# A change to a kernel

A Trainium2 kernel in Tile for eight cores. Each change is traced through the code before it is run; then its result is given, and at the end why.

## The inputs

From the reference program:

~~~python
kernel_name = 'mk_adj_ffn_d1_adj_r2_495cfe'
_drawn_inputs = setup_float32
def setup_float32(seed: int=0):
    np.random.seed(seed)
    _w = jnp.asarray
    def _rec_inputs():
        import jax
        import jax.numpy as jnp
        _gk = jax.random.key(0)
        x = 4.136e-05 + 0.9999 * jax.random.normal(jax.random.fold_in(_gk, 1), (2048, 256), jnp.float32)
        _a = jax.random.bernoulli(jax.random.fold_in(_gk, 2), 0.00195312, (2048, 2048))
        _a = jnp.logical_or(_a, jnp.swapaxes(_a, -1, -2))
        _af = _a.astype(jnp.float32)
        adj = _af
        return (x, adj)
    x, adj = _rec_inputs()
    def _L0_gnn_setup():
        import jax, jax.numpy as jnp
        import numpy as np
        N = 8192
        D_IN = 256
        D_OUT = 256
        AVG_DEG = 32.0
        key = jax.random.key(0)
        k1, k2, k3, k4 = jax.random.split(key, 4)
        p = AVG_DEG / N
        adjacency = (jax.random.uniform(k1, (N, N)) < p).astype(jnp.float32)
        adjacency = jnp.maximum(adjacency, adjacency.T)
        node_degree = jnp.sum(adjacency, axis=1, keepdims=True) + 1.0
        x = jax.random.normal(k2, (N, D_IN), dtype=jnp.float32)
        W = jax.random.normal(k3, (D_IN, D_OUT), dtype=jnp.float32) * (1.0 / np.sqrt(D_IN))
        b = jax.random.normal(k4, (D_OUT,), dtype=jnp.float32) * 0.01
        return {'x': x, 'adjacency': adjacency, 'node_degree': node_degree, 'W': W, 'b': b}
    _L0_gnn_all = _L0_gnn_setup()
    _L0_gnn_in = {k: v for k, v in _L0_gnn_all.items() if k in ('W', 'b')}
    del _L0_gnn_all
    def _L0_ffn_setup():
        import jax, jax.numpy as jnp
        import numpy as np
        E = 8
        K = 1
        D = 256
        I = 1024
        B, T = (2, 1024)
        key = jax.random.key(0)
        ks = jax.random.split(key, 7)
        s = 0.02
        x = jax.random.normal(ks[0], (B, T, D), jnp.float32)
        gate_w = jax.random.normal(ks[1], (E, D), jnp.float32) * s
        w1 = jax.random.normal(ks[2], (E, I, D), jnp.float32) * s
        w2 = jax.random.normal(ks[3], (E, D, I), jnp.float32) * s
        w3 = jax.random.normal(ks[4], (E, I, D), jnp.float32) * s
        sw1 = jax.random.normal(ks[5], (I, D), jnp.float32) * s
        sw2 = jax.random.normal(ks[6], (D, I), jnp.float32) * s
        return {'x': x, 'gate_w': gate_w, 'w1': w1, 'w2': w2, 'w3': w3, 'sw1': sw1, 'sw2': sw2}
    _L0_ffn_all = _L0_ffn_setup()
    _L0_ffn_in = {k: v for k, v in _L0_ffn_all.items() if k in ('gate_w', 'w1', 'w2', 'w3', 'sw1', 'sw2')}
    del _L0_ffn_all
    return {'x': x, 'adj': adj, 'L0_gnn_W': _L0_gnn_in['W'], 'L0_gnn_b': _L0_gnn_in['b'], 'L0_ffn_gate_w': _L0_ffn_in['gate_w'], 'L0_ffn_w1': _L0_ffn_in['w1'], 'L0_ffn_w2': _L0_ffn_in['w2'], 'L0_ffn_w3': _L0_ffn_in['w3'], 'L0_ffn_sw1': _L0_ffn_in['sw1'], 'L0_ffn_sw2': _L0_ffn_in['sw2']}
def setup_float32(seed=0):
    import zlib
    import numpy as np
    out = dict(_drawn_inputs(seed))
    spreads = {}
    factors = {'L0_gnn_b': 8.0}
    for name, (base, spread) in spreads.items():
        noise = np.random.default_rng([zlib.crc32(name.encode()), seed]).standard_normal(out[name].shape)
        drawn = base * np.exp(spread * noise) if base else spread * noise
        out[name] = jnp.asarray(drawn.astype(out[name].dtype))
    for name, factor in factors.items():
        out[name] = (out[name] * factor).astype(out[name].dtype)
    return out
def setup_inputs():
    return {k: jnp.asarray(v).astype(jnp.bfloat16) for k, v in setup_float32(0).items()}
~~~

## The kernel

This version passes the check below.

~~~python
import concourse.bass as bass
import concourse.tile as tile
from concourse import mybir
from concourse.replica_groups import get_cc_xor_peer_info
BF = mybir.dt.bfloat16
F16 = mybir.dt.float16
F32 = mybir.dt.float32
U32 = mybir.dt.uint32
I32 = mybir.dt.int32
ALU = mybir.AluOpType
ACT = mybir.ActivationFunctionType
ENG = mybir.EngineType
AX = mybir.AxisListType
GROUPS = [list(range(8))]
CORES = ("core_a", "core_b", "hbm")
E, D, I, CAP = 8, 256, 1024, 64
NS = E * CAP
EPS = 1e-5
GATHER = (0, 1, 2, 13)
LIM = (32, 64)
def input_shard_spec():
    return {
        "x": (CORES, None),
        "adj": (CORES, None),
        "L0_ffn_sw1": (CORES, None),
        "L0_ffn_sw2": (None, CORES),
    }
def kernel(tc, ins, outs):
    with (
        tc.sbuf_pool(name="cst", bufs=1) as cst,
        tc.sbuf_pool(name="wk", bufs=1) as wk,
        tc.sbuf_pool(name="rot", bufs=3) as rot,
        tc.tile_pool(name="dram", bufs=1, space=bass.MemoryType.DRAM) as dram,
        tc.psum_pool(name="ptr", bufs=3) as ptr,
        tc.psum_pool(name="pmm", bufs=5) as pmm,
        tc.manual_schedule(engines={ENG.PE, ENG.Activation, ENG.DVE, ENG.Pool, ENG.SP}),
    ):
        body(tc, ins, outs[0], cst, wk, rot, ptr, pmm, dram)
def body(tc, ins, out, cst, wk, rot, ptr, pmm, dram):
    nc = tc.nc
    V, A, P, G = nc.vector, nc.scalar, nc.tensor, nc.gpsimd
    def after(inst, other, why):
        tc.add_manual_dep(inst.ins, other.ins.name,
                          mybir.DependencyInfo(mybir.DependencyClass.Sync, mybir.DependencyReason.DATA), reason=why)
    yg = [wk.tile([128, 8, 128], BF, name=f"yg{r}{k}") for r in range(2) for k in range(2)]
    swg = [wk.tile([128, 8, 256], BF, name=f"swg{k}") for k in range(2)]
    recv = wk.tile([128, E, 2 * CAP], BF, name="recv")
    yr = [wk.tile([128, 1 + (c == 0), D], BF, name=f"yr{c}") for c in range(3)]
    ev = [wk.tile([128, 7, D], BF, name=f"ev{r}") for r in range(2)]
    shared = [t[:] for t in (*yg, *swg, recv, *yr, *ev)]
    with tc.collective(replica_groups=GROUPS, shared_outs=shared, sems=14) as cc:
        steps(tc, nc, ins, out, cst, wk, rot, ptr, pmm, dram, cc, yg, swg, recv, yr, ev, V, A, P, G, after)
def steps(tc, nc, ins, out, cst, wk, rot, ptr, pmm, dram, cc, yg, swg, recv, yr, ev, V, A, P, G, after):
    A.preload_act_table(ACT.Sqrt)
    xo = wk.tile([128, 2, D], BF, name="xo")
    nc.sync.dma_start(out=xo[:], in_=ins["x"].rearrange("(r p) d -> p r d", p=128))
    Wsb = cst.tile([128, 2, D], BF, name="Wsb")
    nc.sync.dma_start(out=Wsb[:], in_=ins["L0_gnn_W"].rearrange("(k p) n -> p k n", p=128))
    adjn = wk.tile([128, 2, 2048], BF, name="adjn")
    av = ins["adj"].rearrange("(r p) j -> p r j", p=128)
    gw = cst.tile([8, D], BF, name="gw")
    bB = cst.tile([128, D], BF, name="bB")
    gc = cst.tile([128, D], BF, name="gc")
    G.memset(gc[:], 0.0)
    for q in range(4):
        nc.sync.dma_start(out=adjn[:, :, 512 * q:512 * q + 512], in_=av[:, :, 512 * q:512 * q + 512])
    nc.sync.dma_start(out=bB[:], in_=ins["L0_gnn_b"][:].unsqueeze(0).to_broadcast([128, D]))
    nc.sync.dma_start(out=gw[:], in_=ins["L0_ffn_gate_w"][:, :])
    me = nc.sync.partition_id()
    ident = cst.tile([128, 128], BF, name="ident")
    ones = cst.tile([128, 128], BF, name="ones")
    tri = cst.tile([128, 128], BF, name="tri")
    neg = cst.tile([128, 128], BF, name="neg")
    epst = cst.tile([128, 1], F32, name="epst")
    V.memset(ones[:], 1.0)
    V.memset(neg[:], -1.0)
    V.memset(epst[:], EPS)
    G.affine_select(out=ident[:], in_=ones[:], compare_op=ALU.is_equal, fill=0.0, base=0,
                    pattern=[[-1, 128]], channel_multiplier=1)
    G.affine_select(out=tri[:], in_=ones[:], compare_op=ALU.is_gt, fill=0.0, base=0,
                    pattern=[[1, 128]], channel_multiplier=-1)
    key = cst.tile([128, 4, E, 16], F16, name="key")
    G.iota(key[:], pattern=[[16, 4], [256, E], [1, 16]], base=0, channel_multiplier=0,
           allow_small_or_imprecise_dtypes=True)
    io8 = cst.tile([128, 2, E], U32, name="io8")
    G.iota(io8[:], pattern=[[0, 2], [1, E]], base=0, channel_multiplier=0)
    key8 = cst.tile([128, E], BF, name="key8")
    G.iota(key8[:], pattern=[[2, E]], base=0, channel_multiplier=0, allow_small_or_imprecise_dtypes=True)
    kp = cst.tile([128, 4], F32, name="kp")
    G.iota(kp[:], pattern=[[16, 4]], base=0, channel_multiplier=1, allow_small_or_imprecise_dtypes=True)
    p16 = cst.tile([128, 4], I32, name="p16")
    G.iota(p16[:], pattern=[[0, 4]], base=0, channel_multiplier=1)
    mhalf = cst.tile([128, 2], F32, name="mhalf")
    G.memset(mhalf[:], -0.5)
    def stats(src, name):
        st = rot.tile([128, 2, 6], F32, name=name + "_st")
        mv = rot.tile([128, 2, 2], F32, name=name + "_mv")
        for k in range(2):
            V.bn_stats(out=st[:, k, :], in_=src[:, k, :])
        for k in range(2):
            V.bn_aggr(out=mv[:, k, :], in_=st[:, k, :])
        return mv
    adjT = wk.tile([128, 16, 256], BF, name="adjT")
    def adj_chunk(q):
        pt = ptr.tile([128, 4, 256], BF, name="pt")
        for k in range(4):
            j = 4 * q + k
            for r in range(2):
                P.transpose(pt[:, k, 128 * r:128 * r + 128], adjn[:, r, 128 * j:128 * j + 128], ident[:])
        (A.copy if q % 2 else V.tensor_copy)(out=adjT[:, 4 * q:4 * q + 4, :], in_=pt[:])
    def keep_warm(n):
        w = ptr.tile([128, 4, 128], F32, name="pt")
        P.matmul(w[:, 0:n], lhsT=ones[:], rhs=ones[:].unsqueeze(1).to_broadcast([128, n, 128]), start=True, stop=True)
    for _ in range(4):
        keep_warm(4)
    xT = wk.tile([128, 2, 2, 128], BF, name="xT")
    pt = ptr.tile([128, 2, 2, 128], BF, name="pt")
    for r in range(2):
        for m in range(2):
            P.transpose(pt[:, r, m, :], xo[:, r, 128 * m:128 * m + 128], ident[:])
    ncs = pmm.tile([128, D], F32, name="mm")
    for k in range(2):
        P.matmul(ncs[:], lhsT=neg[:], rhs=Wsb[:, k, :], start=k == 0, stop=k == 1)
    for r in range(2):
        A.copy(out=xT[:, r], in_=pt[:, r])
    mvx = stats(xo, "lno")
    ncb = wk.tile([128, D], F32, name="ncb")
    V.tensor_copy(out=ncb[:], in_=ncs[:])
    rsx = wk.tile([128, 2], F32, name="rsx")
    A.activation(rsx[:], mvx[:, :, 1], ACT.Sqrt, bias=epst[:])
    yo = [wk.tile([128, D], BF, name=f"yo{r}") for r in range(2)]
    yc = wk.tile([128, 2, D], F32, name="yc")
    yps = [pmm.tile([128, D], F32, name="mm") for r in range(2)]
    V.reciprocal(out=rsx[:], in_=rsx[:])
    held = []
    for r in range(2):
        for m in range(2):
            P.matmul(yps[r][:], lhsT=xT[:, r, m, :], rhs=Wsb[:, m, :], start=m == 0, stop=m == 1)
        for c in (slice(0, 128), slice(128, 256)) if r == 0 else (slice(0, 256),):
            V.scalar_tensor_tensor(out=yc[:, r, c], in0=ncb[:, c], scalar=mvx[:, r, 0:1], in1=yps[r][:, c],
                                   op0=ALU.mult, op1=ALU.add)
            held.append(A.mul(out=yo[r][:, c], in_=yc[:, r, c], mul=rsx[:, r:r + 1]))
    for k in range(4):
        inc = cc.remote_dma_broadcast_einops(yg[k][:], yo[k // 2][:, 128 * (k % 2):128 * (k % 2) + 128],
                                             remote_sem=cc.sems[GATHER[k]], repeat="R p f -> S p R f")
        cc.wait_inc(cc.sems[GATHER[k]], inc, acquire=[yg[k][:]])
    swo = [wk.tile([128, 256], BF, name=f"swo{k}") for k in range(2)]
    after(nc.sync.dma_start(out=swo[0][:], in_=ins["L0_ffn_sw1"][:, :]), held[1], "behind the gather")
    after(nc.sync.dma_start(out=swo[1][:].rearrange("p (k i) -> p k i", k=2),
                            in_=ins["L0_ffn_sw2"].rearrange("(k p) i -> p k i", p=128)), held[2], "behind the gather")
    w1n = wk.tile([128, 8, D], BF, name="w1n")
    w3n = wk.tile([128, 8, D], BF, name="w3n")
    w2n = wk.tile([128, 2, I], BF, name="w2n")
    mine = bass.ds(me, 1)
    for t, src in ((w1n, ins["L0_ffn_w1"][mine, :, :].rearrange("e (t p) d -> p (e t) d", p=128)),
                   (w3n, ins["L0_ffn_w3"][mine, :, :].rearrange("e (t p) d -> p (e t) d", p=128)),
                   (w2n, ins["L0_ffn_w2"][mine, :, :].rearrange("e (t p) i -> p (e t) i", p=128))):
        after(nc.sync.dma_start(out=t[:], in_=src), held[2], "weights behind the gather")
    gm = cst.tile([8, 1], F32, name="gm")
    gj = cst.tile([8, D], F32, name="gj")
    gT = cst.tile([128, 2, 8], BF, name="gT")
    gps = [pmm.tile([128, D], F32, name="mm") for r in range(2)]
    adj_chunk(0)
    adj_chunk(1)
    adj_chunk(2)
    for r in range(2):
        P.matmul(gps[r][:], lhsT=ident[:], rhs=yo[r][:], start=True, stop=False)
    adj_chunk(3)
    swT = wk.tile([128, 2, 256], BF, name="swT")
    def sw_turn():
        pt = ptr.tile([128, 2, 256], BF, name="pt")
        for k in range(2):
            for m in range(2):
                P.transpose(pt[:, k, 128 * m:128 * m + 128], swo[k][:, 128 * m:128 * m + 128], ident[:])
        A.copy(out=swT[:], in_=pt[:])
    def sw_gather(k):
        inc = cc.remote_dma_broadcast_einops(swg[k][:], swT[:, k, :], remote_sem=cc.sems[3 + 9 * k],
                                             repeat="R p f -> S p R f")
        cc.wait_inc(cc.sems[3 + 9 * k], inc, acquire=[swg[k][:]])
    deg = wk.tile([128, 2], F32, name="deg")
    rdeg = wk.tile([128, 2], F32, name="rdeg")
    junk = wk.tile([128, 2048], BF, name="junk")
    dg1 = wk.tile([128, 128], BF, name="dg1")
    yb = [wk.tile([128, D], BF, name=f"yb{r}") for r in range(2)]
    for r in range(2):
        G.tensor_tensor(out=yb[r][:], in0=yo[r][:], in1=bB[:], op=ALU.add)
    for r in range(2):
        V.tensor_scalar(out=junk[:], in0=adjn[:, r, :], scalar1=0.0, scalar2=0.0, op0=ALU.not_equal,
                        op1=ALU.add, accum_out=deg[:, r:r + 1])
        V.tensor_scalar(out=deg[:, r:r + 1], in0=deg[:, r:r + 1], scalar1=1.0, scalar2=None, op0=ALU.max)
        if r == 0:
            V.reciprocal(out=rdeg[:, r:r + 1], in_=deg[:, r:r + 1])
    V.tensor_scalar(out=dg1[:], in0=ident[:], scalar1=deg[:, 1:2], scalar2=None, op0=ALU.mult)
    V.reciprocal(out=rdeg[:, 1:2], in_=deg[:, 1:2])
    w1T = wk.tile([128, 2, I], BF, name="w1T")
    w3T = wk.tile([128, 2, I], BF, name="w3T")
    w2T = wk.tile([128, 8, D], BF, name="w2T")
    def w_turn(pt, w, k, half):
        for t in range(4):
            P.transpose(pt[:, 128 * t:128 * t + 128], (w1n, w3n)[w][:, 4 * half + t, 128 * k:128 * k + 128], ident[:])
    def w_up(w, k, half):
        pt = ptr.tile([128, 512], BF, name="pt")
        w_turn(pt, w, k, half)
        A.copy(out=(w1T, w3T)[w][:, k, 512 * half:512 * half + 512], in_=pt[:])
    def w_up_both(w, half):
        pt = pmm.tile([128, 2, 512], BF, name="mm")
        for k in range(2):
            w_turn(pt[:, k], w, k, half)
        return dict(out=(w1T, w3T)[w][:, :, 512 * half:512 * half + 512], in_=pt[:])
    def w_down(q, eng=A.copy):
        pt = ptr.tile([128, 2, D], BF, name="pt")
        for t in range(2):
            for k in range(2):
                i = 2 * q + t
                P.transpose(pt[:, t, 128 * k:128 * k + 128], w2n[:, k, 128 * i:128 * i + 128], ident[:])
        eng(out=w2T[:, 2 * q:2 * q + 2, :], in_=pt[:])
    ru = wk.tile([128, 2, D], BF, name="ru")
    x1 = wk.tile([128, 2, D], BF, name="x1")
    st = wk.tile([128, 2, 6], F32, name="lnh_st")
    mvh = wk.tile([128, 2, 2], F32, name="lnh_mv")
    x1T = wk.tile([128, 2, 2, 128], BF, name="x1T")
    rsh = wk.tile([128, 2], F32, name="rsh")
    vh = wk.tile([128, 2], F32, name="vh")
    nmr = wk.tile([128, 1], F32, name="nmr")
    lgs = wk.tile([128, 2, 8], F32, name="lgs")
    mx = wk.tile([128, 2, 8], F32, name="mx")
    ix = wk.tile([128, 2, 8], U32, name="ix")
    oh = wk.tile([128, 2, 8], BF, name="oh")
    slot = wk.tile([128, 2], F32, name="slot")
    ck = wk.tile([128, 2, 8], F32, name="ck")
    h = wk.tile([128, 2, D], BF, name="h")
    hT = wk.tile([128, 2, 256], BF, name="hT")
    S = [wk.tile([128, LIM[r] // 16, E, 16], BF, name=f"S{r}") for r in range(2)]
    def neighbours(r, k):
        for s in range(8):
            P.matmul(gps[r][:, 128 * k:128 * k + 128], lhsT=adjT[:, 2 * s + 1, 128 * r:128 * r + 128],
                     rhs=yg[2 + k][:, s, :], start=False, stop=s == 7 and k == 1 and r == 0)
    def first_half():
        for k, half in ((0, range(6)), (1, range(6)), (0, (6, 7)), (1, (6, 7))):
            for s in half:
                for r in range(2):
                    P.matmul(gps[r][:, 128 * k:128 * k + 128], lhsT=adjT[:, 2 * s, 128 * r:128 * r + 128],
                             rhs=yg[k][:, s, :], start=False, stop=False)
    def x1_turn(r):
        pt = ptr.tile([128, 2, 128], BF, name="pt")
        for m in range(2):
            P.transpose(pt[:, m, :], x1[:, r, 128 * m:128 * m + 128], ident[:])
        A.copy(out=x1T[:, r], in_=pt[:])
    gate = pmm.tile([128, 4, 8], F32, name="mm")
    lg, cn = gate[:, 0:2], gate[:, 2:4]
    def logits(r):
        for m in range(2):
            P.matmul(lg[:, r, :], lhsT=x1T[:, r, m, :], rhs=gT[:, m, :], start=m == 0, stop=m == 1)
    def counts(r):
        P.matmul(cn[:, r, :], lhsT=ones[:], rhs=key8[:], start=True, stop=False)
        if r:
            P.matmul(cn[:, r, :], lhsT=ones[:], rhs=oh[:, 0, :], start=False, stop=False)
        P.matmul(cn[:, r, :], lhsT=tri[:], rhs=oh[:, r, :], start=False, stop=True)
    def pick(r):
        V.scalar_tensor_tensor(out=ck[:, r, :], in0=cn[:, r, :], scalar=1.0, in1=oh[:, r, :], op0=ALU.mult,
                               op1=ALU.mult, accum_out=slot[:, r:r + 1])
    def spread(r):
        V.tensor_scalar(out=S[r][:], in0=key[:, :LIM[r] // 16], scalar1=slot[:, r:r + 1], scalar2=None,
                        op0=ALU.is_equal)
    def variance(r):
        V.tensor_scalar(out=vh[:, r:r + 1], in0=mvh[:, r, 1:2], scalar1=EPS, scalar2=None, op0=ALU.add)
        G.tensor_tensor(out=rsh[:, r:r + 1], in0=vh[:, r:r + 1], in1=mhalf[:, 0:1], op=ALU.pow)
    def onehot(r):
        V.tensor_tensor(out=oh[:, r, :], in0=io8[:, r, :], in1=ix[:, r, 0:1].to_broadcast([128, 8]), op=ALU.is_equal)
    first_half()
    A.preload_act_table(ACT.Gelu)
    A.activation(gj[:], gw[:], ACT.Identity, scale=-1.0 / D, accum_out=gm[:])
    A.activation(gc[0:8, :], gw[:], ACT.Identity, bias=gm[:])
    for r in range(2):
        for k in range(2):
            neighbours(r, k)
    P.matmul(gps[1][:], lhsT=dg1[:], rhs=yb[1][:], start=False, stop=True)
    V.scalar_tensor_tensor(out=ru[:, 0, :], in0=gps[0][:], scalar=rdeg[:, 0:1], in1=yb[0][:], op0=ALU.mult, op1=ALU.add)
    V.scalar_tensor_tensor(out=x1[:, 0, :], in0=ru[:, 0, :], scalar=0.0, in1=xo[:, 0, :], op0=ALU.max, op1=ALU.add)
    A.activation(ru[:, 1, :], gps[1][:], ACT.Relu, scale=rdeg[:, 1:2])
    V.bn_stats(out=st[:, 0, :], in_=x1[:, 0, :])
    V.bn_aggr(out=mvh[:, 0, :], in_=st[:, 0, :])
    variance(0)
    V.tensor_add(out=x1[:, 1, :], in0=ru[:, 1, :], in1=xo[:, 1, :])
    V.bn_stats(out=st[:, 1, :], in_=x1[:, 1, :])
    x1_turn(0)
    pt = ptr.tile([128, 2, 128], BF, name="pt")
    for m in range(2):
        P.transpose(pt[:, m, :], gc[:, 128 * m:128 * m + 128], ident[:])
    A.copy(out=gT[:], in_=pt[:, :, 0:8])
    sw_turn()
    sw_gather(0)
    later_a = w_up_both(0, 1)
    logits(0)
    x1_turn(1)
    w_up(0, 0, 0)
    w_up(0, 1, 0)
    V.tensor_copy(out=lgs[:, 0, :], in_=lg[:, 0, :])
    V.bn_aggr(out=mvh[:, 1, :], in_=st[:, 1, :])
    V.max(out=mx[:, 0, :], in_=lgs[:, 0, :])
    variance(1)
    G.tensor_scalar(out=h[:, 1, 0:128], in0=x1[:, 1, 0:128], scalar1=mvh[:, 1, 0:1], scalar2=rsh[:, 1:2],
                    op0=ALU.subtract, op1=ALU.mult)
    V.max_index(out=ix[:, 0, :], in_max=mx[:, 0, :], in_values=lgs[:, 0, :])
    logits(1)
    V.tensor_copy(out=lgs[:, 1, :], in_=lg[:, 1, :])
    onehot(0)
    V.max(out=mx[:, 1, :], in_=lgs[:, 1, :])
    later_b = w_up_both(1, 1)
    counts(0)
    V.tensor_scalar(out=h[:, 0, :], in0=x1[:, 0, :], scalar1=mvh[:, 0, 0:1], scalar2=rsh[:, 0:1],
                    op0=ALU.subtract, op1=ALU.mult)
    V.max_index(out=ix[:, 1, :], in_max=mx[:, 1, :], in_values=lgs[:, 1, :])
    V.scalar_tensor_tensor(out=nmr[:], in0=mvh[:, 1, 0:1], scalar=-1.0, in1=rsh[:, 1:2], op0=ALU.mult, op1=ALU.mult)
    A.activation(h[:, 1, 128:256], x1[:, 1, 128:256], ACT.Identity, bias=nmr[:], scale=rsh[:, 1:2])
    pick(0)
    onehot(1)
    later_c = w_up_both(1, 0)
    counts(1)
    spread(0)
    pick(1)
    spread(1)
    slotk = wk.tile([128, 2], F16, name="slotk")
    V.tensor_copy(out=slotk[:], in_=slot[:])
    slots = dram.tile([2, 128], F16, name="slots")
    slotB = wk.tile([128, 2, 128], F16, name="slotB")
    nc.sync.dma_start(out=slots[:].rearrange("r p -> p r"), in_=slotk[:])
    nc.sync.dma_start(out=slotB[:], in_=slots[:].unsqueeze(0).to_broadcast([128, 2, 128]))
    send = wk.tile([128, E, 2, CAP], BF, name="send")
    def dispatch(m, r, a, b):
        P.matmul(sp[m][:, a:b], lhsT=h[:, r, 128 * m:128 * m + 128], rhs=S[r][:, a:b], start=r == 0 or a > 0, stop=r == 1)
    pt = ptr.tile([128, 2, 256], BF, name="pt")
    for r in range(2):
        for m in range(2):
            P.transpose(pt[:, m, 128 * r:128 * r + 128], h[:, r, 128 * m:128 * m + 128], ident[:])
    A.copy(out=hT[:], in_=pt[:])
    sp = [pmm.tile([128, 4, E, 16], F32, name="mm") for m in range(2)]
    for m in range(2):
        dispatch(m, 0, 0, 2)
    for m in range(2):
        dispatch(m, 1, 0, 2)
        dispatch(m, 1, 2, 4)
    for m in range(2):
        (V.tensor_copy, A.copy)[m](out=send[:, :, m, :].rearrange("p e (t l) -> p t e l", l=16), in_=sp[m][:])
    rv, sv = recv[:], send[:].rearrange("p e m c -> p e (m c)")
    inc = cc.remote_dma_broadcast_einops(rv, sv, remote_sem=cc.sems[4], rearrange="R P S F -> S P R F")
    cc.wait_inc(cc.sems[4], inc, acquire=[rv])
    sw_gather(1)
    for late in (later_c, later_a, later_b):
        V.tensor_copy(**late)
    thr = wk.tile([128, 2], F32, name="thr")
    late = wk.tile([128, 2], F32, name="late")
    lm = wk.tile([128, 2, E], BF, name="lm")
    lmf = wk.tile([128, 2, E], F32, name="lmf")
    for r in range(2):
        V.tensor_scalar(out=thr[:, r:r + 1], in0=ix[:, r, 0:1], scalar1=256.0, scalar2=float(LIM[r]), op0=ALU.mult,
                        op1=ALU.add)
    V.tensor_tensor(out=late[:], in0=slot[:], in1=thr[:], op=ALU.is_ge)
    for r in range(2):
        V.tensor_scalar(out=lm[:, r, :], in0=oh[:, r, :], scalar1=late[:, r:r + 1], scalar2=None, op0=ALU.mult)
    V.tensor_copy(out=lmf[:], in_=lm[:])
    V.tensor_scalar(out=p16[:], in0=p16[:], scalar1=4, scalar2=None, op0=ALU.logical_shift_right)
    V.scalar_tensor_tensor(out=kp[:], in0=p16[:], scalar=240.0, in1=kp[:], op0=ALU.mult, op1=ALU.add)
    gs = wk.tile([128, 8, 256], BF, name="gs")
    for i in range(0, 8, 2):
        hp = ptr.tile([128, 2, 256], F32, name="pt")
        for v in range(2):
            for m in range(2):
                P.matmul(hp[:, v, :], lhsT=swg[0][:, i + v, 128 * m:128 * m + 128], rhs=hT[:, m, :],
                         start=m == 0, stop=m == 1)
        A.activation(gs[:, i:i + 2, :], hp[:], ACT.Gelu)
    A.preload_act_table(ACT.Silu)
    ha = wk.tile([128, 8, NS], BF, name="ha")
    rvv = recv[:].rearrange("p e (m t l) -> p m t e l", l=16, m=2)
    ST = wk.tile([128, 6, 128], BF, name="ST")
    op = [None, None]
    def shared_down(r):
        op[r] = ptr.tile([128, D], F32, name="pt")
        if r:
            P.matmul(op[r][:], lhsT=ident[:], rhs=x1[:, r, :], start=True, stop=False)
        for i in range(8):
            P.matmul(op[r][:], lhsT=gs[:, i, 128 * r:128 * r + 128], rhs=swg[1][:, i, :], start=r == 0 and i == 0,
                     stop=False)
    def down(t):
        yp = pmm.tile([128, D], F32, name="mm")
        for i in range(8):
            P.matmul(yp[:], lhsT=ha[:, i, 128 * t:128 * t + 128], rhs=w2T[:, i, :], start=i == 0, stop=i == 7)
        return yp
    w_down(0, V.tensor_copy)
    rank8 = cst.tile([1, E], F32, name="rank8")
    G.iota(rank8[:], pattern=[[-1, E]], base=E, channel_multiplier=0, allow_small_or_imprecise_dtypes=True)
    tj = wk.tile([128, E, 2, 16], BF, name="tj")
    tn = wk.tile([128, 1], F32, name="tn")
    tnb = wk.tile([128, 1], BF, name="tnb")
    hit = wk.tile([1, 1 + E], F32, name="hit")
    hits = wk.tile([1, 2], F32, name="hits")
    which = wk.tile([1, E], F32, name="which")
    some = wk.tile([1, 1], I32, name="some")
    nli = wk.tile([1, 3 + E], I32, name="nli")
    for i in range(8):
        hh = pmm.tile([128, 2, 256], F32, name="mm")
        for v, w in enumerate((w1T, w3T)):
            for m in range(2):
                P.matmul(hh[:, v, :], lhsT=w[:, m, 128 * i:128 * i + 128], rhs=rvv[:, m, 0:2],
                         start=m == 0, stop=m == 1)
        if i == 0:
            V.tensor_scalar(out=tj[:], in0=recv[:].rearrange("p e (m c) -> p e m c", m=2)[:, :, :, 48:64], scalar1=0.0,
                            scalar2=0.0, op0=ALU.not_equal, op1=ALU.add, accum_out=tn[:])
            V.tensor_copy(out=tnb[:], in_=tn[:])
        s1 = rot.tile([128, 256], BF, name="s1")
        A.activation(s1[:], hh[:, 0, :], ACT.Silu)
        V.tensor_mul(out=ha[:, i, 0:256], in0=s1[:], in1=hh[:, 1, :])
        if i % 2 and i > 1:
            w_down(i // 2)
        if i == 4:
            nl = pmm.tile([128, 1 + E], F32, name="mm")
            P.matmul(nl[:, 0:1], lhsT=ones[:], rhs=tnb[:], start=True, stop=True)
            for r in range(2):
                P.matmul(nl[:, 1:1 + E], lhsT=ones[:], rhs=lm[:, r, :], start=r == 0, stop=r == 1)
            V.tensor_scalar(out=hit[:], in0=nl[0:1, :], scalar1=0.0, scalar2=None, op0=ALU.is_gt)
        if i == 5:
            V.tensor_reduce(out=hits[:, 0:1], in_=hit[:], axis=AX.X, op=ALU.add)
        if i == 6:
            V.tensor_copy(out=some[:], in_=hits[:, 0:1])
    V.tensor_tensor(out=hits[:, 1:2], in0=hits[:, 0:1], in1=hit[:, 0:1], op=ALU.subtract)
    V.tensor_copy(out=nli[:, 2:3], in_=hit[:, 0:1])
    V.tensor_tensor(out=hit[:, 1:1 + E], in0=hit[:, 1:1 + E], in1=rank8[:], op=ALU.mult)
    V.tensor_copy(out=nli[:, 1:2], in_=hits[:, 1:2])
    V.max(out=which[:], in_=hit[:, 1:1 + E])
    V.tensor_scalar(out=nli[:, 3:3 + E], in0=which[:], scalar1=-1.0, scalar2=float(E), op0=ALU.mult, op1=ALU.add)
    for r in range(2):
        for t in range(LIM[r] // 16):
            V.tensor_scalar(out=ST[:, 2 * r + t, :], in0=slotB[:, r, :], scalar1=kp[:, t:t + 1], scalar2=None,
                            op0=ALU.is_equal)
    shared_down(0)
    ys = [wk.tile([128, 1 + (c == 0), D], BF, name=f"ys{c}") for c in range(3)]
    G.memset(ys[2][:], 0.0)
    A.copy(out=ys[0][:, 0, :], in_=down(0)[:])
    some = nc.values_load(some[:], min_val=0, max_val=E + 1)
    A.copy(out=ys[0][:, 1, :], in_=down(1)[:])
    def back(c):
        inc = cc.remote_dma_broadcast_einops(yr[c][:], ys[c][:], remote_sem=cc.sems[5 + c],
                                             rearrange="R (S a) t c -> S (R a) t c")
        cc.wait_inc(cc.sems[5 + c], inc, acquire=[yr[c][:]])
    back(0)
    fn = [wk.tile([128, 8, D], BF, name=f"fn{k}") for k in range(2)]
    f2 = wk.tile([128, 2, I], BF, name="f2")
    fT = [wk.tile([128, 2, I], BF, name=f"fT{k}") for k in range(2)]
    f2T = wk.tile([128, 8, D], BF, name="f2T")
    fh = wk.tile([128, 8, 256], BF, name="fh")
    def up(t):
        for i in range(0, 8, 2):
            hh = pmm.tile([128, 2, 2, 128], F32, name="mm")
            for v, w in enumerate((w1T, w3T)):
                for j in range(2):
                    for m in range(2):
                        P.matmul(hh[:, v, j, :], lhsT=w[:, m, 128 * (i + j):128 * (i + j) + 128], rhs=rvv[:, m, t],
                                 start=m == 0, stop=m == 1)
            s1 = rot.tile([128, 2, 128], BF, name="s1")
            A.activation(s1[:], hh[:, 0], ACT.Silu)
            V.tensor_mul(out=ha[:, i:i + 2, 128 * t:128 * t + 128], in0=s1[:], in1=hh[:, 1])
    with tc.If(some > 0):
        last = nc.values_load(nli[:, 2:3], min_val=0, max_val=1)
        with tc.If(last > 0):
            up(3)
            A.copy(out=ys[2][:, 0, :], in_=down(3)[:])
        local = nc.values_load(nli[:, 1:2], min_val=0, max_val=E)
        with tc.If(local > 0):
            with tc.For_i(0, local) as n:
                e = nc.values_load(nli[:, bass.ds(n + 3, 1)], min_val=0, max_val=E - 1)
                one = bass.ds(e, 1)
                for k, name in enumerate(("L0_ffn_w1", "L0_ffn_w3")):
                    nc.sync.dma_start(out=fn[k][:], in_=ins[name][one, :, :].rearrange("e (t p) d -> p (e t) d", p=128))
                nc.sync.dma_start(out=f2[:], in_=ins["L0_ffn_w2"][one, :, :].rearrange("e (t p) i -> p (e t) i", p=128))
                with tc.For_i(0, 2) as half:
                    for q in range(4):
                        ts, cs = bass.ds(half * 4 + q, 1), bass.ds(half * 512 + 128 * q, 128)
                        for k in range(2):
                            pt = pmm.tile([128, 2, 128], BF, name="mm")
                            for m in range(2):
                                P.transpose(pt[:, m, :], fn[k][:, ts, 128 * m:128 * m + 128].rearrange("p a b -> p (a b)"),
                                            ident[:])
                            A.copy(out=fT[k][:, :, cs], in_=pt[:])
                        pt = pmm.tile([128, D], BF, name="mm")
                        for m in range(2):
                            P.transpose(pt[:, 128 * m:128 * m + 128], f2[:, m, cs], ident[:])
                        V.tensor_copy(out=f2T[:, ts, :].rearrange("p a b -> p (a b)"), in_=pt[:])
                with tc.For_i(0, 2) as half:
                    for q in range(4):
                        ts, cs = bass.ds(half * 4 + q, 1), bass.ds(half * 512 + 128 * q, 128)
                        hh = pmm.tile([128, 2, 256], F32, name="mm")
                        for k in range(2):
                            for m in range(2):
                                P.matmul(hh[:, k, :], lhsT=fT[k][:, m, cs], rhs=hT[:, m, :], start=m == 0, stop=m == 1)
                        s1 = rot.tile([128, 256], BF, name="s1")
                        A.activation(s1[:], hh[:, 0, :], ACT.Silu)
                        V.tensor_mul(out=fh[:, ts, :].rearrange("p a b -> p (a b)"), in0=s1[:], in1=hh[:, 1, :])
                for r in range(2):
                    yp = pmm.tile([128, D], F32, name="mm")
                    for i in range(8):
                        P.matmul(yp[:], lhsT=fh[:, i, 128 * r:128 * r + 128], rhs=f2T[:, i, :], start=i == 0,
                                 stop=i == 7)
                    V.scalar_tensor_tensor(out=x1[:, r, :], in0=yp[:], scalar=lmf[:, r, one], in1=x1[:, r, :],
                                           op0=ALU.mult, op1=ALU.add)
    back(2)
    up(2)
    o = [wk.tile([128, D], BF, name=f"o{r}") for r in range(2)]
    NEAR = 3
    def deliver(r):
        for arm in tc.SwitchCoreId([ENG.Pool], n=128):
            rank = arm.logical % 8
            peers = [get_cc_xor_peer_info(arm.logical - rank + s, s) for s in range(1, 8)]
            groups = ((peers[:NEAR], slice(0, NEAR), 9), (peers[NEAR:], slice(NEAR, 7), 10)) if r else ((peers, slice(0, 7), 8),)
            if rank:
                to = peers[rank - 1]
                cc.remote_dma(ev[r][:, rank - 1, :], o[r][:], remote_sem=cc.sems[groups[r and rank > NEAR][2]],
                              pid=to.peer_pid, routing_id=to.peer_routing_id, dma_engine_mask=to.peer_dma_mask,
                              local_sem=None if r else cc.sems[11])
                if r:
                    cc.wait_inc(cc.sems[11], to.peer_dma_mask.bit_count(), acquire_for_writing=[o[0][:]],
                                block_collective=True)
            else:
                for ps, ranks, sem in groups:
                    cc.wait_inc(cc.sems[sem], sum(p.peer_dma_mask.bit_count() for p in ps), acquire=[ev[r][:, ranks]])
    for t in range(2):
        P.matmul(op[0][:], lhsT=ST[:, t, :], rhs=yr[0][:, t, :], start=False, stop=t == 1)
    V.tensor_add(out=o[0][:], in0=op[0][:], in1=x1[:, 0, :])
    deliver(0)
    A.copy(out=ys[1][:, 0, :], in_=down(2)[:])
    back(1)
    shared_down(1)
    for t in (0, 1, 3, 2):
        P.matmul(op[1][:], lhsT=ST[:, 2 + t, :], rhs=yr[(0, 0, 1, 2)[t]][:, t % 2 if t < 2 else 0, :], start=False,
                 stop=t == 2)
    A.copy(out=o[1][:], in_=op[1][:])
    deliver(1)
    ov = out.rearrange("(e r p) d -> r p e d", p=128, r=2)
    with tc.If(me == 0):
        for r in range(2):
            nc.sync.dma_start(out=ov[r][:, 0, :], in_=o[r][:])
            for a, b in (((0, 7),), ((0, NEAR), (NEAR, 7)))[r]:
                nc.sync.dma_start(out=ov[r][:, 1 + a:1 + b, :], in_=ev[r][:, a:b, :])
~~~

## The check

Each version is built for the chip and then run in the instruction-level simulator with its race detector on. The run must end, and the outputs must be finite and agree with the reference within bounds. A version can fail by a data race, a semaphore race, a deadlock, NaN or inf, wrong values, a read of memory that it has not written, or a refusal by the build. The simulator fills memory that was never written with NaN and refuses most reads of bytes that still belong to an earlier tile. Tile gives a tile its slot at its first write; tiles of one tag take their slots in the order in which the code first writes them, while other ready work may be reordered; a deadlock over slots is found when the kernel is built.

## Change 1, to the kernel above

~~~diff
--- before.py
+++ after.py
@@ -167,12 +167,6 @@
         P.matmul(gps[r][:], lhsT=ident[:], rhs=yo[r][:], start=True, stop=False)
     adj_chunk(3)
     swT = wk.tile([128, 2, 256], BF, name="swT")
-    def sw_turn():
-        pt = ptr.tile([128, 2, 256], BF, name="pt")
-        for k in range(2):
-            for m in range(2):
-                P.transpose(pt[:, k, 128 * m:128 * m + 128], swo[k][:, 128 * m:128 * m + 128], ident[:])
-        A.copy(out=swT[:], in_=pt[:])
     def sw_gather(k):
         inc = cc.remote_dma_broadcast_einops(swg[k][:], swT[:, k, :], remote_sem=cc.sems[3 + 9 * k],
                                              repeat="R p f -> S p R f")
@@ -190,22 +184,25 @@
         V.tensor_scalar(out=deg[:, r:r + 1], in0=deg[:, r:r + 1], scalar1=1.0, scalar2=None, op0=ALU.max)
         if r == 0:
             V.reciprocal(out=rdeg[:, r:r + 1], in_=deg[:, r:r + 1])
-    V.tensor_scalar(out=dg1[:], in0=ident[:], scalar1=deg[:, 1:2], scalar2=None, op0=ALU.mult)
-    V.reciprocal(out=rdeg[:, 1:2], in_=deg[:, 1:2])
     w1T = wk.tile([128, 2, I], BF, name="w1T")
     w3T = wk.tile([128, 2, I], BF, name="w3T")
     w2T = wk.tile([128, 8, D], BF, name="w2T")
     def w_turn(pt, w, k, half):
         for t in range(4):
             P.transpose(pt[:, 128 * t:128 * t + 128], (w1n, w3n)[w][:, 4 * half + t, 128 * k:128 * k + 128], ident[:])
-    def w_up(w, k, half):
+    def w_up(w, k, half, later=False):
         pt = ptr.tile([128, 512], BF, name="pt")
         w_turn(pt, w, k, half)
-        A.copy(out=(w1T, w3T)[w][:, k, 512 * half:512 * half + 512], in_=pt[:])
-    def w_up_both(w, half):
+        turned = dict(out=(w1T, w3T)[w][:, k, 512 * half:512 * half + 512], in_=pt[:])
+        if later:
+            return turned
+        A.copy(**turned)
+    def w_up_both(w, half, between=lambda: None):
         pt = pmm.tile([128, 2, 512], BF, name="mm")
         for k in range(2):
             w_turn(pt[:, k], w, k, half)
+            if k == 0:
+                between()
         return dict(out=(w1T, w3T)[w][:, :, 512 * half:512 * half + 512], in_=pt[:])
     def w_down(q, eng=A.copy):
         pt = ptr.tile([128, 2, D], BF, name="pt")
@@ -274,33 +271,44 @@
     for r in range(2):
         for k in range(2):
             neighbours(r, k)
+    V.scalar_tensor_tensor(out=ru[:, 0, :], in0=gps[0][:], scalar=rdeg[:, 0:1], in1=yb[0][:], op0=ALU.mult, op1=ALU.add)
+    V.tensor_scalar(out=dg1[:], in0=ident[:], scalar1=deg[:, 1:2], scalar2=None, op0=ALU.mult)
+    V.scalar_tensor_tensor(out=x1[:, 0, :], in0=ru[:, 0, :], scalar=0.0, in1=xo[:, 0, :], op0=ALU.max, op1=ALU.add)
+    V.reciprocal(out=rdeg[:, 1:2], in_=deg[:, 1:2])
     P.matmul(gps[1][:], lhsT=dg1[:], rhs=yb[1][:], start=False, stop=True)
-    V.scalar_tensor_tensor(out=ru[:, 0, :], in0=gps[0][:], scalar=rdeg[:, 0:1], in1=yb[0][:], op0=ALU.mult, op1=ALU.add)
-    V.scalar_tensor_tensor(out=x1[:, 0, :], in0=ru[:, 0, :], scalar=0.0, in1=xo[:, 0, :], op0=ALU.max, op1=ALU.add)
     A.activation(ru[:, 1, :], gps[1][:], ACT.Relu, scale=rdeg[:, 1:2])
     V.bn_stats(out=st[:, 0, :], in_=x1[:, 0, :])
     V.bn_aggr(out=mvh[:, 0, :], in_=st[:, 0, :])
+    V.tensor_add(out=x1[:, 1, :], in0=ru[:, 1, :], in1=xo[:, 1, :])
     variance(0)
-    V.tensor_add(out=x1[:, 1, :], in0=ru[:, 1, :], in1=xo[:, 1, :])
     V.bn_stats(out=st[:, 1, :], in_=x1[:, 1, :])
-    x1_turn(0)
-    pt = ptr.tile([128, 2, 128], BF, name="pt")
+    pw = ptr.tile([128, 2, 256], BF, name="pt")
+    def sw_turn(k):
+        for m in range(2):
+            P.transpose(pw[:, k, 128 * m:128 * m + 128], swo[k][:, 128 * m:128 * m + 128], ident[:])
+    sw_turn(0)
+    pt = ptr.tile([128, 4, 128], BF, name="pt")
     for m in range(2):
-        P.transpose(pt[:, m, :], gc[:, 128 * m:128 * m + 128], ident[:])
-    A.copy(out=gT[:], in_=pt[:, :, 0:8])
-    sw_turn()
+        P.transpose(pt[:, m, :], x1[:, 0, 128 * m:128 * m + 128], ident[:])
+    for m in range(2):
+        P.transpose(pt[:, 2 + m, :], gc[:, 128 * m:128 * m + 128], ident[:])
+    A.copy(out=x1T[:, 0], in_=pt[:, 0:2])
+    A.copy(out=gT[:], in_=pt[:, 2:4, 0:8])
+    sw_turn(1)
+    A.copy(out=swT[:], in_=pw[:])
     sw_gather(0)
-    later_a = w_up_both(0, 1)
-    logits(0)
-    x1_turn(1)
-    w_up(0, 0, 0)
-    w_up(0, 1, 0)
+    def second_row():
+        x1_turn(1)
+        logits(0)
+    later_a = w_up_both(0, 1, second_row)
     V.tensor_copy(out=lgs[:, 0, :], in_=lg[:, 0, :])
     V.bn_aggr(out=mvh[:, 1, :], in_=st[:, 1, :])
     V.max(out=mx[:, 0, :], in_=lgs[:, 0, :])
     variance(1)
     G.tensor_scalar(out=h[:, 1, 0:128], in0=x1[:, 1, 0:128], scalar1=mvh[:, 1, 0:1], scalar2=rsh[:, 1:2],
                     op0=ALU.subtract, op1=ALU.mult)
+    w_up(0, 0, 0)
+    w10 = w_up(0, 1, 0, later=True)
     V.max_index(out=ix[:, 0, :], in_max=mx[:, 0, :], in_values=lgs[:, 0, :])
     logits(1)
     V.tensor_copy(out=lgs[:, 1, :], in_=lg[:, 1, :])
@@ -308,15 +316,18 @@
     V.max(out=mx[:, 1, :], in_=lgs[:, 1, :])
     later_b = w_up_both(1, 1)
     counts(0)
-    V.tensor_scalar(out=h[:, 0, :], in0=x1[:, 0, :], scalar1=mvh[:, 0, 0:1], scalar2=rsh[:, 0:1],
-                    op0=ALU.subtract, op1=ALU.mult)
-    V.max_index(out=ix[:, 1, :], in_max=mx[:, 1, :], in_values=lgs[:, 1, :])
     V.scalar_tensor_tensor(out=nmr[:], in0=mvh[:, 1, 0:1], scalar=-1.0, in1=rsh[:, 1:2], op0=ALU.mult, op1=ALU.mult)
     A.activation(h[:, 1, 128:256], x1[:, 1, 128:256], ACT.Identity, bias=nmr[:], scale=rsh[:, 1:2])
+    A.copy(**w10)
+    V.max_index(out=ix[:, 1, :], in_max=mx[:, 1, :], in_values=lgs[:, 1, :])
+    V.tensor_scalar(out=h[:, 0, 0:128], in0=x1[:, 0, 0:128], scalar1=mvh[:, 0, 0:1], scalar2=rsh[:, 0:1],
+                    op0=ALU.subtract, op1=ALU.mult)
+    onehot(1)
+    V.tensor_scalar(out=h[:, 0, 128:256], in0=x1[:, 0, 128:256], scalar1=mvh[:, 0, 0:1], scalar2=rsh[:, 0:1],
+                    op0=ALU.subtract, op1=ALU.mult)
     pick(0)
-    onehot(1)
+    counts(1)
     later_c = w_up_both(1, 0)
-    counts(1)
     spread(0)
     pick(1)
     spread(1)
@@ -387,6 +398,7 @@
             P.matmul(yp[:], lhsT=ha[:, i, 128 * t:128 * t + 128], rhs=w2T[:, i, :], start=i == 0, stop=i == 7)
         return yp
     w_down(0, V.tensor_copy)
+    w_down(1)
     rank8 = cst.tile([1, E], F32, name="rank8")
     G.iota(rank8[:], pattern=[[-1, E]], base=E, channel_multiplier=0, allow_small_or_imprecise_dtypes=True)
     tj = wk.tile([128, E, 2, 16], BF, name="tj")
@@ -410,7 +422,7 @@
         s1 = rot.tile([128, 256], BF, name="s1")
         A.activation(s1[:], hh[:, 0, :], ACT.Silu)
         V.tensor_mul(out=ha[:, i, 0:256], in0=s1[:], in1=hh[:, 1, :])
-        if i % 2 and i > 1:
+        if i % 2 and i > 3:
             w_down(i // 2)
         if i == 4:
             nl = pmm.tile([128, 1 + E], F32, name="mm")
~~~

### Trace

1. The hunks in order.
 - The old `sw_turn()` goes: one `ptr` tile "pt", four transposes, copy to `swT`.
 - `dg1` and `rdeg[:,1:2]` leave the degree block. `w_up` gains `later`, `w_up_both` gains `between`.
 - After `neighbours`: DVE order becomes ru0, dg1, x1 row 0, reciprocal; then the closing `gps[1]` matmul. `tensor_add` moves before `variance(0)`.
 - `pw` (tag "pt", [128,2,256] BF) is filled by `sw_turn(0)` and `sw_turn(1)` around a shared `pt` ([128,4,128] BF) holding the x1 row 0 and gc transposes.
 - `second_row` runs `x1_turn(1)` and `logits(0)` between the halves of `later_a`. `w_up(0,0,0)` and `w10` follow the `h[:,1,0:128]` operation.
 - `nmr`, the activation and `A.copy(**w10)` come earlier; `h[:,0]` is split in two; `onehot(1)` precedes `pick(0)`; `counts(1)` precedes `later_c`.
 - `w_down(1)` goes before the expert loop; the loop condition becomes `i > 3`.

2. Are `dg1` and `rdeg[:,1:2]` written before their readers? `deg[:,1:2]` is finished by the `ALU.max` line in the untouched loop. `dg1` is then written on DVE, and `P.matmul(gps[1][:], lhsT=dg1[:], ...)` comes after it in the code. The reciprocal precedes `A.activation(ru[:, 1, :], ..., scale=rdeg[:, 1:2])`. Tile derives both cross-engine waits. DVE reaches `dg1` only after ru0, which needs `gps[0]`, and `gps[0]` is complete after `neighbours(0,1)`, with no dependence on `dg1`. There is no cycle.

3. Does the closing matmul still meet its accumulation? `gps[1]` was opened with `start=True` by the identity matmul, and everything since has `start=False`. It has its own tile, hence its own bank, so no other start clears its bits. The DVE read of `gps[0]` is on another bank. The sum is the same.

4. Normalisation reordering: `variance(0)` reads `mvh[:,0,1:2]`, written by the `bn_aggr` two lines above. `tensor_add` reads `ru[:,1]`, from ACT, and `bn_stats` of row 1 follows it. Pool keeps the order variance(0), `sw_gather(0)`, variance(1), `h[:,1,0:128]`. No operand is read early.

5. "pt" slots, three of them. First writes now run pw, pt (x1 and gc), `x1_turn(1)`, `w_up(0,0,0)`, w10, hT. The earlier adj chunks were copied out before `first_half`, so pw=0, pt=1, x1_turn=2.
 `w_up(0,0,0)` needs a release: ACT issues x1T row 0, gT, swT, in that order, and these free slots 1 and 0. Their producers are transposes ahead of `w_up` on PE. `w_up` takes one and w10 another. hT takes slot 2, freed by the x1T row 1 copy, or the one freed by the `w_up` copy.
 Does w10, held until after the `h[:,1,128:256]` activation, block that activation? The activation waits for `nmr`. DVE before `nmr` holds the lgs copy of row 1 (needs `logits(1)`), onehot(0) and max. PE work up to `logits(1)` needs x1T row 1 and gT, not w10's release. `later_b` and `counts(0)` follow on PE and need no "pt". No circle closes.

6. Is `pw` read half written? `sw_turn(0)` fills `pw[:,0]`, `sw_turn(1)` fills `pw[:,1]`, and `A.copy(out=swT[:], in_=pw[:])` follows both. The transposes into `pt` between them go to a different bank. A bf16 transpose clears its own bank's bits and overwrites, as the Trainium skill's PSUM page states, so data in the other columns stays. Each run is 128 elements from an even offset, so every pair is an aligned word.
 Within the shared `pt`, all four transposes precede the two ACT copies in the code; the copy of `pt[:,0:2]` therefore waits for the whole bank's writes rather than meeting the gc transposes. 4·128·2 = 1024 bytes fits a bank.

7. "mm" slots, five of them. ncs=0, yps=1,2, gps=3,4; the first three are read out early. `later_a` is first written by its k=0 transposes, then gate by `logits(0)` inside `between`, then `later_b`, `later_c`: taking 0, 1, 2 and the released gps slot 3. sp[0] takes slot 4, freed by the ru reads. sp[1] needs gate's slot, released by `pick(1)`; `pick(1)` needs `counts(1)`, which is on PE ahead of the dispatches. The late copies of a, b, c come after the dispatch, and neither sp tile depends on them. Five suffice.

8. The gate bank. `logits(0)` needs x1T row 0 and gT; `x1_turn(1)` ahead of it on PE needs x1 row 1, which needs the closing matmul issued earlier. It closes. The lgs copy of row 0 comes before `logits(1)` in the code. `counts(0)` comes after the lgs copy of row 1.
 Now `counts(1)` opens with `start=True` on the same bank: does it break `counts(0)`? That group ended earlier on PE, and only bits are cleared, not data. `pick(0)` is written in the code before `counts(1)`, so Tile makes PE wait for that DVE read; DVE reaches `pick(0)` with `counts(0)` already issued, and onehot(1) ahead of it. Neither a bank conflict nor a cycle results. `counts(1)` reads both rows of `oh`, both written by then.

9. The moved h pieces: `h[:,0,0:128]` and `h[:,0,128:256]` together cover the old `h[:,0,:]`, with the same scalars, and both precede the hT transposes and the dispatch. `nmr` reads `rsh[:,1:2]` from Pool after variance(1). DVE waits for Pool there; Pool's own wait is for x1 and for `swT` before the gather, both produced earlier on ACT and PE.

10. Are all the weights turned? w1T columns 0:512: k=0 by `w_up`, k=1 by w10's ACT copy. w1T 512:1024 by `later_a`; w3T by `later_b` and `later_c`. All are copied before the expert loop. w2T: q=0 and q=1 before the loop, `i % 2 and i > 3` gives i=5 → q=2 and i=7 → q=3. All eight chunks are written before `down(0)`. The extra `w_down(1)` takes a "pt" slot after the four hp tiles; those are freed by Gelu activations earlier on ACT, and its copy is on ACT after them.

11. Names: `pw` exists before `sw_turn(k)` is called; no zero-argument call of `sw_turn` remains; `second_row` uses `x1_turn` and `logits`, both defined above. ACT and DVE alone read PSUM. `sw_gather(0)` still follows the `swT` copy, with semaphore 3 and the same increments.

12. Weighing: the riskiest access is `counts(1)` writing gate's bank beside `pick(0)`, closed by `pick(0)` preceding it in code so that Tile orders the pair. The held w10 tile is the next risk, closed by the slot count of step 5. No fault was found; the forecast is that the version passes.

Verdict before the run: it passes the check (chance of passing: 91 in 100).

### Result

The version passed the check.

## Why change 1 passed

A near version read memory that it had not written, or went out of bounds:

~~~text
concourse.bass_interp.WorkerFailure: Worker process crashed during simulation: 4 (exit code 1), 7 (exit code 1), 8 (exit code 1)
Worker 4 raised RuntimeError: Attempt to read data for sbuf tensor dg1_283 (id: 56) accessed memory that's uninitialized
(The other workers' errors are in this exception's `raised`, and on stderr.)
~~~

From that version to this one:

~~~diff
--- before.py
+++ after.py
@@ -272,5 +272,4 @@
         for k in range(2):
             neighbours(r, k)
-    P.matmul(gps[1][:], lhsT=dg1[:], rhs=yb[1][:], start=False, stop=True)
     V.scalar_tensor_tensor(out=ru[:, 0, :], in0=gps[0][:], scalar=rdeg[:, 0:1], in1=yb[0][:], op0=ALU.mult, op1=ALU.add)
     V.tensor_scalar(out=dg1[:], in0=ident[:], scalar1=deg[:, 1:2], scalar2=None, op0=ALU.mult)
~~~

The easiest break was `dg1`. The change takes `V.tensor_scalar(out=dg1[:], ...)` out of the degree block and sets it after `neighbours`, so whether `P.matmul(gps[1][:], lhsT=dg1[:], ...)` is safe now depends on which side of that write it stands. Here it stands below both the `dg1` write and the `rdeg[:, 1:2]` reciprocal; the tool then derives the wait of the matmul on the DVE write.

The rule comes from the code and the message: a read is tied only to writes the code has already made.

The near version differs by one line, the same matmul kept also in its old place, one line before `ru` and two before the `dg1` write. Nothing had written `dg1` at that point, and the run stopped with "sbuf tensor dg1_283 ... uninitialized". Deleting that line leaves the one matmul, after the write. In the kernel before the change the old place was safe, because `dg1` was written in the degree block far above it.

Had the early matmul read good data, two matmuls would on a chip also have added the `dg1` term twice into `gps[1]` (not run).

On a chip. No chip run of this version is shown, and a pass in the simulator leaves that open.

The trace in hindsight. The forecast was right. Step 2 decided it: "comes after it in the code" is the fact that the near version breaks.

Step 1 is false on "`A.copy(**w10)` come earlier". That copy used to follow the transposes inside `w_up(0, 1, 0)`, ahead of the `h[:, 1, 128:256]` activation; it now comes after that activation. Step 5 states it correctly as "held until after".

Step 9 is false on "both produced earlier on ACT and PE": `swT` is copied on ACT, but `V.tensor_add` writes `x1` row 1 on DVE, and Pool also waits for `vh` and `mvh` from DVE. Those DVE writes stand ahead of `nmr` in the code, so its conclusion holds.

Step 12 gave first place to `counts(1)` beside `pick(0)`, yet `pick(0)` came before `counts(1)` in the old code too, and the run that failed failed on `dg1`.

The pass settles the slot doubts of steps 5 and 7 and, in the simulator, the shared bank of step 6.

To carry over. When a change moves the write of an operand later, find every instruction that reads it, and check that no copy of a reader remains above the new place of the write.
